# A change to a kernel

A Trainium2 kernel in Tile. Each change is traced through the code before it is run; then its result is given, and at the end why.

## The inputs

From the reference program:

~~~python
kernel_name = 'mk_gnn_resnorm_d1_gnn_r8_220b8f'
_drawn_inputs = setup_inputs
def setup_inputs(seed: int=0):
    np.random.seed(seed)
    _w = jnp.asarray
    def _rec_inputs():
        import jax
        import jax.numpy as jnp
        _gk = jax.random.key(seed)
        x = -0.0005121 + 1.001 * jax.random.normal(jax.random.fold_in(_gk, 1), (6250, 64), jnp.float32)
        _s = jax.random.randint(jax.random.fold_in(_gk, 2), (100000,), 0, 6250, jnp.int32)
        _d = jax.random.randint(jax.random.fold_in(_gk, 3), (100000,), 0, 6250, jnp.int32)
        _loop = jnp.arange(6250, dtype=jnp.int32)
        src = jnp.concatenate([_s, _d, _loop])
        dst = jnp.concatenate([_d, _s, _loop])
        _o = jnp.argsort(dst, stable=True)
        src = src[_o]
        dst = dst[_o]
        edge_attr_64 = -8.16379e-05 + 0.999858 * jax.random.normal(jax.random.fold_in(_gk, 11), (206250, 64), jnp.float32)
        return (x, src, dst, edge_attr_64)
    x, src, dst, edge_attr_64 = _rec_inputs()
    def _L0_gnn_setup():
        import jax, jax.numpy as jnp
        import numpy as np
        N = 6250
        EG = 200000
        IN = 64
        OUT = 64
        H = 4
        D = OUT // H
        key = jax.random.key(seed)
        ks = jax.random.split(key, 12)
        s = 1.0 / np.sqrt(IN)
        return {'x': jax.random.normal(ks[0], (N, IN), jnp.float32), 'edge_attr': jax.random.normal(ks[1], (EG, IN), jnp.float32), 'edge_index': jax.random.randint(ks[2], (2, EG), 0, N, jnp.int32), 'Wq': jax.random.uniform(ks[3], (OUT, IN), jnp.float32, -s, s), 'bq': jax.random.uniform(ks[4], (OUT,), jnp.float32, -s, s), 'Wk': jax.random.uniform(ks[5], (OUT, IN), jnp.float32, -s, s), 'bk': jax.random.uniform(ks[6], (OUT,), jnp.float32, -s, s), 'We': jax.random.uniform(ks[7], (OUT, IN), jnp.float32, -s, s), 'be': jax.random.uniform(ks[8], (OUT,), jnp.float32, -s, s), 'Wv': jax.random.uniform(ks[9], (OUT, IN), jnp.float32, -s, s), 'bv': jax.random.uniform(ks[10], (OUT,), jnp.float32, -s, s)}
    _L0_gnn_all = _L0_gnn_setup()
    _L0_gnn_in = {k: v for k, v in _L0_gnn_all.items() if k in ('Wq', 'bq', 'Wk', 'bk', 'We', 'be', 'Wv', 'bv')}
    del _L0_gnn_all
    return {'x': x, 'src': src, 'dst': dst, 'edge_attr_64': edge_attr_64, 'L0_gnn_Wq': _L0_gnn_in['Wq'], 'L0_gnn_bq': _L0_gnn_in['bq'], 'L0_gnn_Wk': _L0_gnn_in['Wk'], 'L0_gnn_bk': _L0_gnn_in['bk'], 'L0_gnn_We': _L0_gnn_in['We'], 'L0_gnn_be': _L0_gnn_in['be'], 'L0_gnn_Wv': _L0_gnn_in['Wv'], 'L0_gnn_bv': _L0_gnn_in['bv']}
def setup_inputs(seed=0):
    import zlib
    import numpy as np
    out = dict(_drawn_inputs(seed))
    spreads = {}
    factors = {'L0_gnn_bq': 2.919}
    for name, (base, spread) in spreads.items():
        noise = np.random.default_rng([zlib.crc32(name.encode()), seed]).standard_normal(out[name].shape)
        drawn = base * np.exp(spread * noise) if base else spread * noise
        out[name] = jnp.asarray(drawn.astype(out[name].dtype))
    for name, factor in factors.items():
        out[name] = (out[name] * factor).astype(out[name].dtype)
    return out
~~~

## The kernel

This version passes the check below. Parts that the changes do not touch are left out, as marked.

~~~python
from contextlib import ExitStack
import concourse.bass as bass
import concourse.tile as tile
from concourse import mybir
from concourse._compat import with_exitstack
F32 = mybir.dt.float32
BF16 = mybir.dt.bfloat16
I32 = mybir.dt.int32
AF = mybir.ActivationFunctionType
OP = mybir.AluOpType
AX = mybir.AxisListType
P = 128
N = 6250
C = 64
H = 4
D = C // H
E = 206250
T = -(-E // P)
G = 8
NG = -(-T // G)
STEPS = [(g, 2) for g in range(0, NG - 8, 2)] + [(g, 1) for g in range(NG - 8, NG)]
NS = len(STEPS)
NR2 = 112
LG = 2
RG = 16
NB = 50
NR = P * NB
RING = 8
STEP = 31
SLACK = 27
BATCHES = 16, 32, 47
KEYS = 26 * 8
W = 42
CB = 10
KVB = 5
XG = 4
THIRD = 5
TB = 4
PAD = N
SPARE = N + 1
TABLES = 4
BIG = N // P
REST = N - BIG * P
def tiles_of(g):
    return min(G, T - g * G)
def tiles_in(s):
    return sum(tiles_of(g) for g in groups_of(s))
def groups_of(s):
    return range(STEPS[s][0], STEPS[s][0] + STEPS[s][1])
LAST = NS - 8 - 1
def picks_in(s):
    return 0 <= s <= LAST
def picks_third(s):
    return picks_in(s) and s % THIRD == 0 and STEPS[s + 2][1] == 2
def is_picked(g, j):
    s = max(s for s in range(NS) if STEPS[s][0] <= g)
    return picks_in(s - 2) and g == groups_of(s)[-1] and j >= G - 2 - picks_third(s - 2)
ROWED = 6
ROWS = 8
COLUMN = 2 * G - 4
def is_rowed(s):
    return s % ROWED == 0 and 2 * ROWED <= s < NS - 8
def about_where(g):
    return STEP * g + g // 32
def layer_norm(nc, pool, acc, p, b):
    mean = pool.tile([P, b], F32, name="mean")[:p]
    nc.vector.tensor_reduce(mean, acc, axis=AX.X, op=OP.add)
    nc.vector.tensor_scalar(mean, mean, 1.0 / C, None, op0=OP.mult)
    nc.vector.tensor_sub(acc, acc, mean[:, :, None].to_broadcast([p, b, C]))
    sq = pool.tile([P, b, C], F32, name="sq")[:p]
    nc.scalar.activation(sq, acc, AF.Square)
    var = pool.tile([P, b], F32, name="var")[:p]
    nc.vector.tensor_reduce(var, sq, axis=AX.X, op=OP.add)
    nc.vector.tensor_scalar(var, var, 1.0 / C, 1e-5, op0=OP.mult, op1=OP.add)
    nc.scalar.activation(var, var, AF.Sqrt)
    nc.vector.reciprocal(var, var)
    nc.vector.tensor_mul(acc, acc, var[:, :, None].to_broadcast([p, b, C]))
@with_exitstack
def tile_gnn(ctx: ExitStack, tc: tile.TileContext, x, xT, wT, bias, beT, weT, eT, src, dst, dst_rows,
             src_rows, out):
    nc = tc.nc
    consts = ctx.enter_context(tc.tile_pool(name="consts", bufs=1))
    dram = ctx.enter_context(tc.tile_pool(name="dram", bufs=1, space=bass.MemoryType.DRAM))
    ctx.enter_context(tc.manual_schedule())
    kv_tab = dram.tile([NR, 2 * C], F32, name="kv_tab")
    q3_tab = dram.tile([NR, 3 * C], BF16, name="q3_tab")
    kv_v = kv_tab.rearrange("(p b) c -> p b c", p=P)
    q3_v = q3_tab.rearrange("(p b) (i c) -> p b i c", p=P, i=3)
    src_i = consts.tile([P, T], I32, name="src_i")
    dst_i = consts.tile([P, T], I32, name="dst_i")
    kvs = [consts.tile([P, 2 * G, 2 * C], F32, name=f"kv{i}") for i in range(KVB)]
    def kv_of(g):
        s = max(s for s in range(NS) if STEPS[s][0] <= g)
        j = (g - STEPS[s][0]) * G
        return kvs[s % KVB][:, j:j + G, :]
    diff = consts.tile([P, P], I32, name="diff")
    nc.gpsimd.iota(diff, pattern=[[1, P]], base=0, channel_multiplier=-1)
    col_i = consts.tile([P, P], I32, name="col_i")
    nc.gpsimd.iota(col_i, pattern=[[1, P]], base=0, channel_multiplier=0)
    row_i = consts.tile([P, 1], I32, name="row_i")
    nc.gpsimd.iota(row_i, pattern=[[0, 1]], base=0, channel_multiplier=1)
    ident = consts.tile([P, P], F32, name="ident")
    ident_b = consts.tile([P, P], BF16, name="ident_b")
    row = consts.tile([P, 1], F32, name="row")
    row3 = consts.tile([P, 1], F32, name="row3")
    row50 = consts.tile([P, P], F32, name="row50")
    block2 = consts.tile([P, NB, 2], BF16, name="block2")
    row_b = consts.tile([P, 1], BF16, name="row_b")
    minus_row3 = consts.tile([P, 1], F32, name="minus_row3")
    one_p = consts.tile([P, 1], F32, name="one_p")
    ones_b = consts.tile([3, P], BF16, name="ones_b")
    key = consts.tile([P, T, 2], BF16, name="key")
    key_i = consts.tile([P, KEYS], I32, name="key_i")
    base = consts.tile([2, NR2], I32, name="base")
    above = consts.tile([P, 7, 32], F32, name="above")
    below = consts.tile([P, 7, 32], F32, name="below")
    key_rows = consts.tile([NR2, 2, G * P], BF16, name="key_rows")
    n_wide = consts.tile([1, 1], I32, name="n_wide")
    we_sb = consts.tile([P, 2 * C], F32, name="we_sb")
    be_p = consts.tile([3, G, C], BF16, name="be_p")
    wkv = consts.tile([P, 2, 2 * C], F32, name="wkv")
    bkv_p = consts.tile([3, G // 2, 2 * C], BF16, name="bkv_p")
    parts = consts.tile([P, NB, 3, C], BF16, name="parts")
    be_all = consts.tile([P, C], F32, name="be_all")
    minus_b = consts.tile([P, P], BF16, name="minus_b")
    acc = consts.tile([P, RING, 4, C], F32, name="acc")
    loads = ctx.enter_context(tc.tile_pool(name="loads", bufs=4))
    windows = ctx.enter_context(tc.tile_pool(name="windows", bufs=8))
    ET, QW, at = {}, {}, {}
    def fetch_edges(q):
        lo, hi = q * LG * G // 2, min((q + 1) * LG * G, T) // 2
        et = loads.tile([P, LG * G // 2, P], F32, name="et")
        nc.sync.dma_start(et[:, :hi - lo, :], eT[:, lo:hi, :])
        for g in range(q * LG, min((q + 1) * LG, NG)):
            ET[g] = et[:, (g % LG) * G // 2:(g % LG + 1) * G // 2, :]
    def fetch_queries(g):
        if g % RG == 0:
            for i in range(2):
                _, vs = nc.values_load_multi_w_load_instructions(
                    base[i:i + 1, g // 2:(g + RG) // 2], engines=[mybir.EngineType.SP], min_val=0,
                    max_val=N, skip_runtime_bounds_check_because="the least of some destinations")
                for k, v in enumerate(vs):
                    at[g + 2 * k + i] = v
        QW[g] = windows.tile([3 * W, C], BF16, name="qw")
        nc.sync.dma_start(QW[g], q3_tab[bass.ds(at[g], W), :].rearrange("n (i c) -> (n i) c", i=3))
    with tc.tile_pool(name="nodes", bufs=1) as nodes, \
            tc.tile_pool(name="chunks", bufs=3) as chunks, \
            tc.tile_pool(name="npsum", bufs=4, space=bass.MemoryType.PSUM) as npsum:
        nc.vector.memset(acc, 0.0)
        about_i = nodes.tile([NG // 2, 2], I32, name="about_i")
        nc.gpsimd.iota(about_i, pattern=[[STEP, 2]], base=0, channel_multiplier=2 * STEP)
        from_i = nodes.tile([P, 7, 32], I32, name="from_i")
        nc.gpsimd.iota(from_i, pattern=[[32 * STEP + 1, 7], [STEP, 32]], base=P - SLACK,
                       channel_multiplier=0)
        block_i = nodes.tile([P, NB, 2], I32, name="block_i")
        nc.gpsimd.iota(block_i, pattern=[[1, NB], [0, 2]], base=0, channel_multiplier=0)
        over_i = nodes.tile([P, 6], I32, name="over_i")
        nc.gpsimd.iota(over_i, pattern=[[-16, 6]], base=-16, channel_multiplier=1)
        three_i = nodes.tile([P, W], I32, name="three_i")
        nc.gpsimd.iota(three_i, pattern=[[-3, W]], base=-3, channel_multiplier=1)
        src_x = nodes.tile([P, XG * G], I32, name="src_x")
        nc.scalar.dma_start(src_x, src[:, :XG * G])
        w_sb = nodes.tile([C + 1, 3 * C], F32, name="w_sb")
        nc.sync.dma_start(w_sb[:C, :], wT)
        nc.sync.dma_start(w_sb[C:C + 1, :], bias)
        xT_sb = nodes.tile([C + 1, NR], F32, name="xT_sb")
        rows_i = nodes.tile([NR2, 2, G * P], I32, name="rows_i")
        for i in range(NB // CB):
            s = slice(i * CB * P, (i + 1) * CB * P)
            (nc.scalar, nc.sync)[i % 2].dma_start(xT_sb[:C, s], xT[:, s])
            nc.vector.memset(xT_sb[C:C + 1, s], 1.0)
            if i == 0:
                nc.vector.tensor_scalar(w_sb[:, :C], w_sb[:, :C], 1.0 / D ** 0.5, None, op0=OP.mult)
        nc.vector.memset(wkv, 0.0)
        for i in range(2):
            nc.sync.dma_start(wkv[i * C:(i + 1) * C, i, :], wT[:, :2 * C])
        bkv = nodes.tile([3, 2 * C], F32, name="bkv")
        nc.sync.dma_start(bkv, bias[:, :2 * C].to_broadcast([3, 2 * C]))
        bkv_all = nodes.tile([P, 2 * C], F32, name="bkv_all")
        nc.sync.dma_start(bkv_all, bias[:, :2 * C].to_broadcast([P, 2 * C]))
        be_sb = nodes.tile([3, C], F32, name="be_sb")
        nc.sync.dma_start(be_sb, beT.to_broadcast([3, C]))
        nc.sync.dma_start(be_all, beT.to_broadcast([P, C]))
        nc.vector.memset(we_sb, 0.0)
        nc.sync.dma_start(we_sb[:C, :C], weT)
        nc.sync.dma_start(we_sb[C:, C:], weT)
        XS = [nodes.tile([P, G, C], F32, name=f"xs{g}") for g in range(XG)]
        for g in range(XG):
            for j in range(G):
                nc.gpsimd.indirect_dma_start(
                    out=XS[g][:, j, :], out_offset=None, in_=x[:, :],
                    in_offset=bass.IndirectOffsetOnAxis(ap=src_x[:, g * G + j:g * G + j + 1], axis=0))
        nc.vector.tensor_scalar(ident, diff, 0.0, None, op0=OP.is_equal)
        nc.vector.tensor_copy(ident_b, ident)
        nc.vector.tensor_copy(row, row_i)
        about = nodes.tile([NG // 2, 2], F32, name="about")
        nc.vector.tensor_copy(about, about_i)
        over = nodes.tile([P, 6], F32, name="over")
        nc.vector.tensor_scalar(over, over_i, -0.5, None, op0=OP.is_gt)
        more32 = nodes.tile([P, 1], F32, name="more32")
        nc.vector.tensor_reduce(more32, over, axis=AX.X, op=OP.add)
        nc.vector.tensor_scalar(about, about, more32[:NG // 2], None, op0=OP.add)
        three = nodes.tile([P, W], F32, name="three")
        nc.vector.tensor_scalar(three, three_i, -0.5, None, op0=OP.is_gt)
        nc.vector.tensor_reduce(row3, three, axis=AX.X, op=OP.add)
        nc.vector.tensor_scalar(row3, row3, 3.0, None, op0=OP.mult)
        nc.vector.tensor_scalar(minus_row3, row3, -1.0, None, op0=OP.mult)
        nc.vector.tensor_scalar(minus_b, ident, -1.0, None, op0=OP.mult)
        nc.vector.tensor_scalar(row50, col_i, float(NB), None, op0=OP.mult)
        nc.vector.tensor_copy(block2, block_i)
        nc.vector.tensor_copy(row_b, row_i)
        nc.vector.memset(one_p, 1.0)
        nc.vector.memset(ones_b, 1.0)
        def three_parts(out_, values, n, times):
            part = nodes.tile([3, n], BF16, name="part", bufs=2)
            mask = nodes.tile([3, 1], F32, name="mask", bufs=2)
            cut = nodes.tile([3, n], F32, name="cut", bufs=2)
            nc.vector.memset(cut, 0.0)
            for i in range(3):
                nc.vector.tensor_copy(part, values)
                nc.vector.tensor_scalar(mask, row[:3], float(i), None, op0=OP.is_equal)
                nc.vector.scalar_tensor_tensor(cut, part, mask, cut, op0=OP.mult, op1=OP.add)
                if i < 2:
                    nc.vector.tensor_sub(values, values, part)
            nc.vector.tensor_copy(out_, cut[:, None, :].to_broadcast([3, times, n]))
        def weights():
            nc.vector.tensor_scalar(wkv[:, :, :C], wkv[:, :, :C], 1.0 / D ** 0.5, None, op0=OP.mult)
            nc.vector.tensor_scalar(bkv[:, :C], bkv[:, :C], 1.0 / D ** 0.5, None, op0=OP.mult)
            nc.vector.tensor_scalar(bkv_all[:, :C], bkv_all[:, :C], 1.0 / D ** 0.5, None, op0=OP.mult)
            three_parts(bkv_p, bkv, 2 * C, G // 2)
        most = nodes.tile([NR2, 2], F32, name="most")
        least = nodes.tile([NR2, 2], F32, name="least")
        def destinations():
            turned = npsum.tile([2, NR2], F32, name="ps")
            nc.tensor.transpose(turned, least, ident[:NR2, :NR2])
            nc.vector.tensor_copy(base, turned)
            nc.vector.tensor_sub(most, most, least)
            nc.vector.tensor_scalar(most, most, W - 0.5, None, op0=OP.is_gt)
            off = nodes.tile([NG // 2, 2], F32, name="off")
# ... lines 240 to 244 left out
            wide = nodes.tile([NR2, 1], F32, name="wide")
            nc.vector.tensor_reduce(wide, most, axis=AX.X, op=OP.add)
            one = nodes.tile([NR2, 1], F32, name="one")
            nc.vector.memset(one, 1.0)
# ... lines 249 to 252 left out
        def masks():
            nc.vector.tensor_scalar(from_i, from_i, P - 1, None, op0=OP.bitwise_and)
            from_f = nodes.tile([P, 7, 32], F32, name="from_f")
            nc.vector.tensor_copy(from_f, from_i)
            nc.vector.tensor_scalar(above, from_f, row, None, op0=OP.is_le)
            nc.vector.tensor_scalar(below, from_f, row, None, op0=OP.is_gt)
        q3 = nodes.tile([P, NB, 3, C], BF16, name="q3")
        for i in range(NB // CB):
            bs = slice(i * CB, (i + 1) * CB)
            kv_sb = chunks.tile([P, CB, 2 * C], F32, name="kv_sb")
            for b in range(0, CB, 2):
                ps = npsum.tile([P, 2, 2 * C], F32, name="ps")
                for u in range(2):
                    c0 = (i * CB + b + u) * P
                    nc.tensor.matmul(ps[:, u, :], xT_sb[:, c0:c0 + P], w_sb[:, :2 * C], start=True,
                                     stop=True)
                nc.scalar.activation(kv_sb[:, b:b + 2, :], ps, AF.Copy)
            nc.sync.dma_start(kv_v[:, bs, :], kv_sb)
            if i == 0:
# ... lines 272 to 279 left out
        nc.vector.tensor_reduce(most, rows_i, axis=AX.X, op=OP.max)
        nc.vector.tensor_reduce(least, rows_i, axis=AX.X, op=OP.min)
        wide, one = destinations()
        late = []
        def rest_of_q():
            q, two = late.pop(0)
            nc.scalar.activation(q3[:, two, 1], q, AF.Copy)
            nc.vector.tensor_sub(q3[:, two, 2], q, q3[:, two, 1])
        for i in range(NB // CB):
            for b in range(0, CB, 2):
                two = slice(i * CB + b, i * CB + b + 2)
                ps = npsum.tile([P, 2, 2 * C], F32, name="ps")
# ... lines 292 to 307 left out
        pw = npsum.tile([1, 1], F32, name="ps")
# ... lines 309 to 312 left out
        def x_turned(g, h):
            tp = npsum.tile([P, 2, P], F32, name="tp", bufs=2)
            for u in range(2):
                j = 4 * h + 2 * u
                nc.tensor.transpose(tp[:, u, :], XS[g][:, j:j + 2, :].rearrange("p j c -> p (j c)"),
                                    ident)
            xe = nodes.tile([P, 2, P], F32, name="xe", bufs=2)
            nc.scalar.activation(xe, tp, AF.Copy)
            return xe
        def first_kv(g, h, xe):
            pv = npsum.tile([P, 4, 2 * C], F32, name="pv", bufs=2)
            for u in range(2):
                nc.tensor.matmul(pv[:, 2 * u:2 * u + 2, :], xe[:, u, :], wkv, start=True, stop=True)
            nc.vector.tensor_add(kv_of(g)[:, 4 * h:4 * h + 4, :], pv,
                                 bkv_all[:, None, :].to_broadcast([P, 4, 2 * C]))
        halves = []
        def parts_of_x(b):
            n = min(TB, NB - b)
            px = npsum.tile([P, 2, 2 * C], F32, name="ps").rearrange("p i (j c) -> p (i j) c", j=2)
            px = px[:, :n]
            for u in range(n):
                nc.tensor.transpose(px[:, u, :], xT_sb[:C, (b + u) * P:(b + u + 1) * P],
                                    ident[:C, :C])
            nc.scalar.activation(parts[:, b:b + n, 0], px, AF.Copy)
            nc.vector.tensor_sub(px, px, parts[:, b:b + n, 0])
            halves.append((px, b, n))
        def rest_of_x():
            px, b, n = halves.pop(0)
            nc.scalar.activation(parts[:, b:b + n, 1], px, AF.Copy)
            nc.vector.tensor_sub(parts[:, b:b + n, 2], px, parts[:, b:b + n, 1])
        order = [(g, h) for g in range(XG) for h in range(2)]
        blocks = list(range(0, NB, TB))
        xe = x_turned(*order[0])
        for i, gh in enumerate(order):
            following = x_turned(*order[i + 1]) if i + 1 < len(order) else None
            for b in blocks[2 * i:2 * i + 2]:
                parts_of_x(b)
            first_kv(*gh, xe)
            xe = following
            while halves:
                rest_of_x()
    def edge_values(pe, et, n, biased=False):
        if not biased:
            nc.tensor.matmul(pe[:, :n, :], ones_b, be_p[:, :n, :], start=True, stop=False,
                             skip_group_check=True)
        for u in range(n // 2):
            nc.tensor.matmul(pe[:, 2 * u:2 * u + 2, :], et[:, u, :], we_sb, start=False,
                             stop=u == n // 2 - 1, skip_group_check=True)
    def keys(t0):
        n = min(KEYS, T - t0)
        nc.vector.tensor_scalar(key_i[:, :n], dst_i[:, t0:t0 + n], P - 1, None, op0=OP.bitwise_and)
        nc.vector.tensor_copy(key[:, t0:t0 + n], key_i[:, :n, None].to_broadcast([P, n, 2]))
    def gather_kv(g, j):
        t = g * G + j
        nc.gpsimd.indirect_dma_start(
            out=kv_of(g)[:, j, :], out_offset=None, in_=kv_tab[:, :],
            in_offset=bass.IndirectOffsetOnAxis(ap=src_i[:, t:t + 1], axis=0))
    for g in range(XG, 2 * KVB - 2):
        for j in range(G):
            if not is_picked(g, j):
                gather_kv(g, j)
    rv = nc.values_load(n_wide[0:1, 0:1], min_val=0, max_val=NR2 * 4)
    with tc.If(rv == 0) as branch:
        with tc.tile_pool(name="work", bufs=2) as work, \
                tc.tile_pool(name="accp", bufs=1) as accp, \
                tc.tile_pool(name="fixed", bufs=1, space=bass.MemoryType.PSUM) as fixed, \
                tc.tile_pool(name="psum", bufs=1, space=bass.MemoryType.PSUM) as psum:
            TO, OH, PE, PQ, M3, PA = ({} for _ in range(6))
            small = fixed.tile([P, 4 * P], F32, name="small")
            col, *from_b = (small[:, i * C:(i + 1) * C].bitcast(BF16) for i in range(4))
            score_all = small[:, 4 * C:4 * C + 2 * G * H]
            pa = small[:, 5 * C:8 * C].rearrange("p (i c) -> p i c", i=3)
            nc.tensor.transpose(col, row_b[:, 0:1].to_broadcast([P, P]), ident_b)
            src_f = accp.tile([P, LAST + 1, 2], F32, name="src_f")
            full = NS - 8 - 2
# ... lines 388 to 391 left out
            for s in range(full, LAST + 1):
                t0 = STEPS[s + 2][0] * G + G - 2
                nc.vector.tensor_copy(src_f[:, s], src_i[:, t0:t0 + 2])
            thirds = [s for s in range(NS) if picks_third(s)]
            src_f3 = accp.tile([P, len(thirds)], F32, name="src_f3")
            t0 = (thirds[0] + 3) * 2 * G - 3
            nc.vector.tensor_copy(src_f3, src_i[:, t0:t0 + 2 * G * THIRD * (len(thirds) - 1) + 1:
                                                2 * G * THIRD])
            pick = fixed.tile([P, 4 * P], F32, name="pick")
            rows3 = pick[:, :6 * C].rearrange("p (k i c) -> p k i c", k=2, i=3)
            pe_all = fixed.tile([P, 2 * G, C], F32, name="pe")
            HOT, FAR, X, R3 = {}, {}, {}, {}
            def pairs(ap):
                return ap.rearrange("p (a b) -> p a b", b=2)
            def wanted(s, i):
                return picks_third(s) if i == 2 else picks_in(s)
            def sources(s, i):
                if wanted(s, i):
                    FAR[s, i] = work.tile([P, P], BF16, name="far", bufs=3)
                    nc.scalar.activation(FAR[s, i], row50, AF.Identity, scale=-1.0,
                                         bias=src_f3[:, thirds.index(s):][:, :1] if i == 2 else
                                         src_f[:, s, i:i + 1])
            def sources_turned(s, i):
                if wanted(s, i):
                    nc.tensor.transpose(from_b[i], FAR.pop((s, i)), ident_b)
            def blocks(h):
                return slice(h * NB // 2, (h + 1) * NB // 2)
            def hots(s, i, h):
                if wanted(s, i):
                    HOT[s, i, h] = work.tile([P, NB // 2, P], BF16, name="hot", bufs=5)
                    shape = [P, NB // 2, P // 2, 2]
                    nc.vector.tensor_tensor(
                        HOT[s, i, h].rearrange("p b (a c) -> p b a c", c=2),
                        pairs(from_b[i])[:, None].to_broadcast(shape),
                        block2[:, blocks(h), None, :].to_broadcast(shape), op=OP.is_equal)
            def picks(s, i, h):
                if wanted(s, i):
                    hot = HOT.pop((s, i, h))
                    if i == 2 and h == 0:
                        R3[s] = psum.tile([P, G, P], F32, name="pb")
                    to = (rows3[:, i] if i < 2 else
                          R3[s].rearrange("p g e -> p (g e)")[:, :3 * C].rearrange("p (i c) -> p i c", i=3))
                    for k in range(NB // 2):
                        b = h * NB // 2 + k
                        nc.tensor.matmul(to, hot[:, k, :], parts[:, b], start=b == 0,
                                         stop=b == NB - 1)
            def picked_third(s):
                if picks_third(s):
                    to = R3.pop(s).rearrange("p g e -> p (g e)")[:, :3 * C]
                    nc.vector.tensor_reduce(X[s][:, 0], to.rearrange("p (i c) -> p c i", i=3),
                                            axis=AX.X, op=OP.add)
            def picked(s):
                if picks_in(s):
                    X[s] = work.tile([P, 3, C], F32, name="xp")
                    nc.vector.tensor_reduce(X[s][:, 1:], rows3.rearrange("p k i c -> p k c i"),
                                            axis=AX.X, op=OP.add)
            def picked_turned(s):
                if picks_in(s):
                    room = psum.tile([P, G, P], F32, name="pb")
                    xe = work.tile([P, 2, P], F32, name="xe")
                    nc.tensor.transpose(room[:, 0, :], X[s][:, 1:].rearrange("p k c -> p (k c)"), ident)
                    if picks_third(s):
                        nc.tensor.transpose(room[:C, 1, :], X[s][:, 0], ident)
                    nc.scalar.activation(xe[:, 0], room[:, 0, :], AF.Copy)
                    if picks_third(s):
                        nc.scalar.activation(xe[:C, 1], room[:C, 1, :], AF.Copy)
                    X[s] = xe, room[:, 4:7, :]
            def picked_kv(s):
                if picks_in(s):
                    xe, kv = X.pop(s)
                    lo = 0 if picks_third(s) else 1
                    n = tiles_in(s + 2)
                    nc.tensor.matmul(kv[:, lo:], ones_b, bkv_p[:, lo:3], start=True, stop=False,
                                     skip_group_check=True)
                    nc.tensor.matmul(kv[:, 1:], xe[:, 0], wkv, start=False, stop=lo == 1,
                                     skip_group_check=True)
                    if lo == 0:
                        nc.tensor.matmul(kv[:, 0], xe[:C, 1], wkv[:C, 0], start=False, stop=True,
                                         skip_group_check=True)
                    nc.scalar.activation(kvs[(s + 2) % KVB][:, n - 3 + lo:n, :], kv[:, lo:], AF.Copy)
            def gather(s):
                for g in groups_of(s):
                    for j in range(tiles_of(g)):
                        if is_rowed(s) and (g - STEPS[s][0]) * G + j == COLUMN:
                            continue
                        if not is_picked(g, j):
                            gather_kv(g, j)
            RS, RK = {}, {}
            def fetch_rows(s):
                to = -(-(s + 3) // ROWED) * ROWED
                k = s - (to - 2 - ROWED)
                if not is_rowed(to):
                    return
                if k == 0:
                    RS[to] = work.tile([1, P], I32, name="rs")
                    t = STEPS[to][0] * G + COLUMN
                    nc.sync.dma_start(RS[to], src_rows[t:t + 1, :])
                    RK[to] = work.tile([P, 2 * C], F32, name="rk")
                for lo in range(k * P // ROWED // ROWS * ROWS, (k + 1) * P // ROWED // ROWS * ROWS, ROWS):
                    _, vs = nc.values_load_multi_w_load_instructions(
                        RS[to][:, lo:lo + ROWS], engines=[mybir.EngineType.SP], min_val=0, max_val=N,
                        skip_runtime_bounds_check_because="sources are nodes")
                    for i, v in enumerate(vs):
                        nc.sync.dma_start(RK[to][lo + i:lo + i + 1, :], kv_tab[bass.ds(v, 1), :])
            def rows_fetched(s):
                if is_rowed(s):
                    nc.scalar.activation(kvs[s % KVB][:, COLUMN, :], RK.pop(s), AF.Copy)
            def spread(g):
                pb = psum.tile([P, G, P], F32, name="pb")
                for b in range(0, tiles_of(g), 4):
                    nc.tensor.matmul(pb[:, b:b + 4, :],
                                     ident_b[:NR2, g // 2:g // 2 + 1].to_broadcast([NR2, P]),
                                     key_rows[:, g % 2, b * P:(b + 4) * P], start=True, stop=True)
                return pb
            def edges(s, k):
                g = STEPS[s][0] + k
                PE[s] = pe_all
                edge_values(PE[s][:, k * G:(k + 1) * G], ET[g], tiles_of(g), s > 0)
            def biases(s):
                n = tiles_in(s)
                nc.scalar.activation(pe_all[:, :n, :], be_all[:, None, :].to_broadcast([P, n, C]),
                                     AF.Copy)
            def onehot_rows(g, pb):
                n = tiles_of(g)
                TO[g] = work.tile([3 * W, G, P], BF16, name="to", bufs=4)
                nc.scalar.activation(TO[g][:, :n, :], pb[:3 * W, :n, :], AF.Square,
                                     bias=minus_row3[:3 * W])
            def onehot_rows_rest(g):
                n = tiles_of(g)
                nc.scalar.activation(TO[g][:, :n, :], TO[g][:, :n, :], AF.Relu, bias=one_p[:3 * W],
                                     scale=-1.0)
            def onehot_edges(s):
                n, t0 = tiles_in(s), STEPS[s][0] * G
                OH[s] = (work.tile([P, 2 * G, P], BF16, name="of") if s < NS - 1 else
                         work.tile([P, n, P], F32, name="last_of", bufs=1))
                shape = [P, n, P // 2, 2]
                nc.vector.tensor_tensor(OH[s].rearrange("p t (a c) -> p t a c", c=2)[:, :n],
                                        pairs(col)[:, None].to_broadcast(shape),
                                        key[:, t0:t0 + n, None, :].to_broadcast(shape),
                                        op=OP.is_equal)
            def queries(s):
                PQ[s] = psum.tile([P, 2 * G, C], F32, name="pq")
                for g in groups_of(s):
                    for j in range(tiles_of(g)):
                        nc.tensor.matmul(PQ[s][:, (g - STEPS[s][0]) * G + j, :], TO[g][:, j, :], QW[g],
                                         start=j == 0, stop=j == tiles_of(g) - 1,
                                         skip_group_check=True)
            def products(s):
                n = tiles_in(s)
                prod = work.tile([P, 2 * G, C], F32, name="prod", bufs=1)
                nc.vector.tensor_mul(prod[:, :n, :], kvs[s % KVB][:, :n, :C], PQ[s][:, :n, :])
                nc.vector.tensor_mul(prod[:, :n, :], prod[:, :n, :], PE[s][:, :n, :])
                return prod
            def scores(s, prod):
                n = tiles_in(s)
                if s < NS - 1:
                    score = score_all[:, :n * H].rearrange("p (g h) -> p g h", h=H)
                else:
                    score = work.tile([P, n, H], F32, name="last_score", bufs=1)
                nc.vector.tensor_reduce(score, prod[:, :n, :].rearrange("p g (h d) -> p g h d", h=H),
                                        axis=AX.X, op=OP.add)
                nc.vector.tensor_scalar(score, score, -5.0, 5.0, op0=OP.max, op1=OP.min)
                nc.scalar.activation(score, score, AF.Exp)
                return score
            def message(s, score):
                n = tiles_in(s)
                if s < NS - 1:
                    M3[s] = work.tile([P, 2 * G, 3, C], BF16, name="msg3")
                    msg = PQ[s]
                else:
                    msg = M3[s] = work.tile([P, n, C], F32, name="last_msg", bufs=1)
                nc.vector.tensor_mul(msg[:, :n, :].rearrange("p g (h d) -> p g h d", h=H),
                                     kvs[s % KVB][:, :n, C:].rearrange("p g (h d) -> p g h d", h=H),
                                     score[:, :, :, None].to_broadcast([P, n, H, D]))
                if s < NS - 1:
                    nc.scalar.activation(M3[s][:, :n, 0, :], msg[:, :n, :], AF.Copy)
                return msg
            def minus(s, msg, i):
                n = tiles_in(s)
                for lo in range(0, n, G):
                    hi = min(n, lo + G)
                    nc.tensor.matmul(msg[:, lo:hi, :], minus_b, M3[s][:, lo:hi, i, :], start=False,
                                     stop=True, skip_group_check=True)
                nc.scalar.activation(M3[s][:, :n, i + 1, :], msg[:, :n, :], AF.Copy)
            def sums(s):
                n = tiles_in(s)
                PA[s] = pa if s < NS - 1 else pa[:, 0, :]
                for j in range(n):
                    nc.tensor.matmul(PA[s], OH[s][:, j, :], M3[s][:, j], start=j == 0, stop=j == n - 1)
            def mask_of(mask, s):
                g = STEPS[s][0]
                return mask[:, g // 32, g % 32:g % 32 + 1]
            def first_row(s):
                return about_where(STEPS[s][0]) - SLACK
            def add(s):
                b = first_row(s) // P
                for k, mask in ((b, above), (b + 1, below)):
                    if 0 <= k < BIG + 1:
                        slot = acc[:, k % RING, :3]
                        nc.vector.scalar_tensor_tensor(slot, PA[s], mask_of(mask, s), slot,
                                                       op0=OP.mult, op1=OP.add)
            B = BIG + 1
            y = accp.tile([P, B, C], F32, name="y")
            stats = accp.tile([P, B, 2], F32, name="stats")
            rstd = accp.tile([P, B], F32, name="rstd")
# ... lines 597 to 600 left out
            def close(b):
                slot = acc[:, b % RING]
                nc.vector.tensor_reduce(y[:, b, :], slot.rearrange("p i c -> p c i"), axis=AX.X,
                                        op=OP.add)
                if b + RING < B:
                    nc.vector.memset(slot[:, :3], 0.0)
                    n = P if b + RING < BIG else REST
                    nc.sync.dma_start(slot[:n, 3], x[(b + RING) * P:(b + RING) * P + n, :])
            def spreads(b):
                six = work.tile([P, 6], F32, name="six")
                nc.vector.bn_stats(six, y[:, b, :])
                nc.vector.bn_aggr(stats[:, b, :], six)
            def roots(lo, hi):
                nc.vector.tensor_scalar(rstd[:, lo:hi], stats[:, lo:hi, 1], 1e-5, None, op0=OP.add)
                nc.scalar.activation(rstd[:, lo:hi], rstd[:, lo:hi], AF.Sqrt)
            def scales(lo, hi):
                nc.vector.reciprocal(rstd[:, lo:hi], rstd[:, lo:hi])
            def norm(b):
                nc.vector.tensor_scalar(y[:, b, :], y[:, b, :], stats[:, b, 0:1], rstd[:, b:b + 1],
                                        op0=OP.subtract, op1=OP.mult)
                n = P if b < BIG else REST
                nc.sync.dma_start(out[b * P:b * P + n, :], y[:n, b, :])
            def last_add(s):
                nc.vector.scalar_tensor_tensor(y[:, B - 1, :], PA[s], mask_of(above, s), y[:, B - 1, :],
                                               op0=OP.mult, op1=OP.add)
            closed, scaled, normed = 0, 0, 0
            sources(0, 0)
# ... lines 628 to 640 left out
            for s in range(NS):
                more = s + 1 < NS
                for g in groups_of(s):
                    if g % LG == 0 and g + 2 * LG < NG:
                        fetch_edges(g // LG + 2)
                if s + 2 < NS:
                    for g in groups_of(s + 2):
                        fetch_queries(g)
                fetch_rows(s)
                nexts = list(groups_of(s + 1)) if more else []
                if s:
                    sums(s - 1)
                sources_turned(s, 1)
                sources_turned(s + 1, 0)
                sources_turned(s, 2)
                prod = products(s)
                picked(s - 1)
                picked_third(s - 1)
                if more:
                    onehot_rows(nexts[0], spread(nexts[0]))
                picks(s, 0, 0)
                score = scores(s, prod)
                if more:
                    biases(s + 1)
                    onehot_rows_rest(nexts[0])
                if more and s:
                    add(s - 1)
                msg = message(s, score)
                if not more:
                    add(s - 1)
                    break
                if s + KVB - 1 < NS:
                    gather(s + KVB - 1)
                if nexts[1:]:
                    onehot_rows(nexts[1], spread(nexts[1]))
# ... lines 676 to 687 left out
                sources(s + 1, 1)
                sources(s + 2, 0)
                sources(s + 1, 2)
                if more:
                    rows_fetched(s + 1)
                    if nexts[0] * G % KEYS == 0:
                        keys(nexts[0] * G)
                    onehot_edges(s + 1)
                    queries(s + 1)
                picks(s, 1, 1)
                for h in range(2):
                    hots(s, 2, h)
                for h in range(2):
                    picks(s, 2, h)
                for h in range(2):
                    hots(s + 1, 0, h)
                if more:
                    while closed < B - 2 and due[closed] <= s:
                        close(closed)
                        spreads(closed)
                        closed += 1
                    if closed in BATCHES and closed > scaled:
                        roots(scaled, closed)
                        scales(scaled, closed)
                        scaled = closed
                    for _ in range(3):
                        if normed < scaled:
                            norm(normed)
                            normed += 1
# ... lines 717 to 729 left out
    with branch.Else():
        sums = [dram.tile([NR, C], F32, name=f"sums{i}") for i in range(TABLES)]
        with tc.tile_pool(name="gconsts", bufs=1) as gc, \
                tc.tile_pool(name="gloads", bufs=3) as loads, \
                tc.tile_pool(name="ggath", bufs=3) as gath, \
                tc.tile_pool(name="gwork", bufs=2) as work, \
                tc.tile_pool(name="gpsum", bufs=2, space=bass.MemoryType.PSUM) as psum:
            zeros = gc.tile([P, NB * C], F32, name="zeros")
# ... lines 738 to 740 left out
            q_tab = dram.tile([NR, C], F32, name="q_tab")
            q_sb = gc.tile([P, NB, C], F32, name="q_sb")
            parts = gc.tile([P, NB, 3, C], BF16, name="parts")
# ... lines 744 to 747 left out
            upto = gc.tile([P, P], F32, name="upto")
            nc.vector.tensor_scalar(upto, diff, 0.0, None, op0=OP.is_le)
            spare = gc.tile([P, 1], F32, name="spare")
            nc.vector.tensor_scalar(spare, row, float(SPARE), None, op0=OP.add)
            dst_f = gc.tile([P, T], F32, name="dst_f")
            nc.vector.tensor_copy(dst_f, dst_i)
            dst_s = gc.tile([P, T], F32, name="dst_s")
            nc.vector.tensor_scalar(dst_s, dst_f, spare, None, op0=OP.subtract)
            ET, Q, AGG, IDX = {}, {}, {}, {}
            def load(g):
                n = tiles_of(g) // 2
                ET[g] = loads.tile([P, G // 2, P], F32, name="get")
                nc.sync.dma_start(ET[g][:, :n, :], eT[:, g * G // 2:g * G // 2 + n, :])
            def gather(g, j):
                if j == 0:
                    Q[g] = gath.tile([P, G, C], F32, name="gq")
                t = g * G + j
                if g >= 2 * KVB - 2 or is_picked(g, j):
                    gather_kv(g, j)
                nc.gpsimd.indirect_dma_start(
                    out=Q[g][:, j, :], out_offset=None, in_=q_tab[:, :],
                    in_offset=bass.IndirectOffsetOnAxis(ap=dst_i[:, t:t + 1], axis=0))
            def scatter(g, j):
                nc.gpsimd.indirect_dma_start(
                    out=sums[(g * G + j) % TABLES][:, :],
                    out_offset=bass.IndirectOffsetOnAxis(ap=IDX[g][:, j:j + 1], axis=0),
                    in_=AGG[g][:, j, :], in_offset=None, compute_op=OP.add)
            def compute(g):
                n = tiles_of(g)
                t0 = g * G
                same = work.tile([P, G, P], F32, name="same")
                count = work.tile([P, G], F32, name="count")
                for b in range(n // 4):
                    pb = psum.tile([P, 4, P], F32, name="gpb")
                    for i in range(4):
                        t = t0 + 4 * b + i
                        nc.tensor.transpose(pb[:, i, :], dst_f[:, t:t + 1].to_broadcast([P, P]), ident)
                    for i in range(4):
                        j = 4 * b + i
# ... lines 787 to 789 left out
                rows = work.tile([P, G], F32, name="rows")
                nc.vector.scalar_tensor_tensor(rows[:, :n], count[:, :n], 1.0, dst_s[:, t0:t0 + n],
                                               op0=OP.is_equal, op1=OP.mult)
                IDX[g] = work.tile([P, G], I32, name="idx", bufs=3)
                nc.vector.tensor_scalar(IDX[g][:, :n], rows[:, :n], spare, None, op0=OP.add)
                pe = psum.tile([P, G, C], F32, name="gpe")
                edge_values(pe, ET[g], n)
                prod = work.tile([P, G, C], F32, name="gprod")
                nc.vector.tensor_mul(prod[:, :n, :], kv_of(g)[:, :n, :C], Q[g][:, :n, :])
                nc.vector.tensor_mul(prod[:, :n, :], prod[:, :n, :], pe[:, :n, :])
                score = work.tile([P, G, H], F32, name="gscore")
                nc.vector.tensor_reduce(score[:, :n, :],
                                        prod[:, :n, :].rearrange("p g (h d) -> p g h d", h=H),
                                        axis=AX.X, op=OP.add)
                nc.vector.tensor_scalar(score[:, :n, :], score[:, :n, :], -5.0, 5.0,
                                        op0=OP.max, op1=OP.min)
                nc.scalar.activation(score[:, :n, :], score[:, :n, :], AF.Exp)
                AGG[g] = work.tile([P, G, C], F32, name="agg", bufs=2)
                msg = work.tile([P, G, C], F32, name="gmsg")
# ... lines 809 to 811 left out
                pa = psum.tile([P, G, C], F32, name="gpa")
# ... lines 813 to 829 left out
        with tc.tile_pool(name="last", bufs=1) as last:
            B = BIG + 1
            def both(move, side, ap):
                move(side[:, :BIG, :], ap[:P * BIG, :].rearrange("(p n) c -> p n c", p=P))
                move(side[:REST, BIG, :], ap[P * BIG:N, :])
            acc = last.tile([P, B, C], F32, name="gacc")
            nc.vector.memset(acc[:, BIG, :], 0.0)
            both(nc.sync.dma_start, acc, x)
            for i, s in enumerate(sums):
                part = last.tile([P, B, C], F32, name="part", bufs=2)
# ... lines 840 to 845 left out
def kernel(x, src, dst, edge_attr_64, L0_gnn_Wq, L0_gnn_bq, L0_gnn_Wk, L0_gnn_bk,
# ... lines 847 to 850 left out
    def padded(a, n, value=0):
        a = np.asarray(a)
        return np.concatenate([a, np.full((n - a.shape[0], *a.shape[1:]), value, a.dtype)])
    def whole(a):
        return np.ascontiguousarray(np.asarray(a))
# ... lines 856 to 871 left out
    args = [nc.dram_tensor(n, a.shape, mybir.dt.from_np(a.dtype), kind="ExternalInput").ap()
            for n, a in arrays.items()]
    args.append(nc.dram_tensor("out", (N, C), F32, kind="ExternalOutput").ap())
# ... lines 875 to 878 left out
~~~

## The check

Each version is built for the chip and then run in the instruction-level simulator with its race detector on. The run must end, and the outputs must be finite and agree with the reference within bounds. A version can fail by a data race, a semaphore race, a deadlock, NaN or inf, wrong values, a read of memory that it has not written, or a refusal by the build. The simulator fills memory that was never written with NaN and refuses most reads of bytes that still belong to an earlier tile. Tile gives a tile its slot at its first write; tiles of one tag take their slots in the order in which the code first writes them, while other ready work may be reordered; a deadlock over slots is found when the kernel is built.

## Change 1, to the kernel above

~~~diff
--- before.py
+++ after.py
@@ -34,7 +34,7 @@
 CB = 10
 KVB = 5
 XG = 4
-THIRD = 5
+THIRD = 4
 TB = 4
 PAD = N
 SPARE = N + 1
@@ -176,7 +176,7 @@
             nc.sync.dma_start(wkv[i * C:(i + 1) * C, i, :], wT[:, :2 * C])
         bkv = nodes.tile([3, 2 * C], F32, name="bkv")
         nc.sync.dma_start(bkv, bias[:, :2 * C].to_broadcast([3, 2 * C]))
-        bkv_all = nodes.tile([P, 2 * C], F32, name="bkv_all")
+        bkv_all = consts.tile([P, 2 * C], F32, name="bkv_all")
         nc.sync.dma_start(bkv_all, bias[:, :2 * C].to_broadcast([P, 2 * C]))
         be_sb = nodes.tile([3, C], F32, name="be_sb")
         nc.sync.dma_start(be_sb, beT.to_broadcast([3, C]))
@@ -435,40 +435,42 @@
                         b = h * NB // 2 + k
                         nc.tensor.matmul(to, hot[:, k, :], parts[:, b], start=b == 0,
                                          stop=b == NB - 1)
-            def picked_third(s):
-                if picks_third(s):
-                    to = R3.pop(s).rearrange("p g e -> p (g e)")[:, :3 * C]
-                    nc.vector.tensor_reduce(X[s][:, 0], to.rearrange("p (i c) -> p c i", i=3),
-                                            axis=AX.X, op=OP.add)
             def picked(s):
                 if picks_in(s):
-                    X[s] = work.tile([P, 3, C], F32, name="xp")
-                    nc.vector.tensor_reduce(X[s][:, 1:], rows3.rearrange("p k i c -> p k c i"),
-                                            axis=AX.X, op=OP.add)
+                    X[s] = [work.tile([P, 3, 2, C], BF16, name="xp")]
+                    nc.scalar.activation(X[s][0].rearrange("p i k c -> p k i c"), rows3, AF.Copy)
+                if picks_third(s):
+                    X[s].append(work.tile([P, 3, C], BF16, name="xp3"))
+                    nc.scalar.activation(X[s][1].rearrange("p i c -> p (i c)"),
+                                         R3.pop(s).rearrange("p g e -> p (g e)")[:, :3 * C], AF.Copy)
             def picked_turned(s):
                 if picks_in(s):
                     room = psum.tile([P, G, P], F32, name="pb")
                     xe = work.tile([P, 2, P], F32, name="xe")
-                    nc.tensor.transpose(room[:, 0, :], X[s][:, 1:].rearrange("p k c -> p (k c)"), ident)
+                    for i in range(3):
+                        nc.tensor.matmul(room[:, 0, :], X[s][0][:, i].rearrange("p k c -> p (k c)"),
+                                         ident_b, start=i == 0, stop=i == 2)
                     if picks_third(s):
-                        nc.tensor.transpose(room[:C, 1, :], X[s][:, 0], ident)
+                        for i in range(3):
+                            nc.tensor.matmul(room[:C, 1, :], X[s][1][:, i], ident_b, start=i == 0,
+                                             stop=i == 2)
                     nc.scalar.activation(xe[:, 0], room[:, 0, :], AF.Copy)
                     if picks_third(s):
                         nc.scalar.activation(xe[:C, 1], room[:C, 1, :], AF.Copy)
                     X[s] = xe, room[:, 4:7, :]
             def picked_kv(s):
                 if picks_in(s):
-                    xe, kv = X.pop(s)
+                    xe, kv = X[s]
+                    nc.tensor.matmul(kv[:, 1:], xe[:, 0], wkv, start=True, stop=True)
+                    if picks_third(s):
+                        nc.tensor.matmul(kv[:, 0], xe[:C, 1], wkv[:C, 0], start=True, stop=True)
+            def picked_bias(s):
+                if picks_in(s):
+                    kv = X.pop(s)[1]
                     lo = 0 if picks_third(s) else 1
                     n = tiles_in(s + 2)
-                    nc.tensor.matmul(kv[:, lo:], ones_b, bkv_p[:, lo:3], start=True, stop=False,
-                                     skip_group_check=True)
-                    nc.tensor.matmul(kv[:, 1:], xe[:, 0], wkv, start=False, stop=lo == 1,
-                                     skip_group_check=True)
-                    if lo == 0:
-                        nc.tensor.matmul(kv[:, 0], xe[:C, 1], wkv[:C, 0], start=False, stop=True,
-                                         skip_group_check=True)
-                    nc.scalar.activation(kvs[(s + 2) % KVB][:, n - 3 + lo:n, :], kv[:, lo:], AF.Copy)
+                    nc.vector.tensor_add(kvs[(s + 2) % KVB][:, n - 3 + lo:n, :], kv[:, lo:],
+                                         bkv_all[:, None, :].to_broadcast([P, 3 - lo, 2 * C]))
             def gather(s):
                 for g in groups_of(s):
                     for j in range(tiles_of(g)):
@@ -653,9 +655,8 @@
                 sources_turned(s, 1)
                 sources_turned(s + 1, 0)
                 sources_turned(s, 2)
+                picked(s - 1)
                 prod = products(s)
-                picked(s - 1)
-                picked_third(s - 1)
                 if more:
                     onehot_rows(nexts[0], spread(nexts[0]))
                 picks(s, 0, 0)
@@ -697,10 +698,14 @@
                 picks(s, 1, 1)
                 for h in range(2):
                     hots(s, 2, h)
+                if picks_third(s):
+                    picked_bias(s - 1)
                 for h in range(2):
                     picks(s, 2, h)
                 for h in range(2):
                     hots(s + 1, 0, h)
+                if not picks_third(s):
+                    picked_bias(s - 1)
                 if more:
                     while closed < B - 2 and due[closed] <= s:
                         close(closed)
~~~

### Trace

1. The diff, hunk by hunk.
- `THIRD` 5 to 4: changes `picks_third`, `is_picked`, `thirds` and the `src_f3` stride.
- `bkv_all` moves from `nodes` to `consts` (512 B per partition).
- `picked_third` goes. `picked` copies `rows3` and `R3` into the bf16 tiles "xp" and "xp3" on ScalarE.
- `picked_turned`: the transposes become three accumulating bf16 matmuls into `room` (tag "pb").
- `picked_kv`: the bias matmul goes, and both matmuls have `start=True`. The new `picked_bias` adds `bkv_all` on VectorE, reads `room`, and writes `kvs[(s + 2) % KVB]`.
- Loop: `picked(s - 1)` comes before `products(s)`, and `picked_bias(s - 1)` comes late in step s.

2. Constants. T = ceil(206250/128) = 1612 and NG = 202. `range(0, 194, 2)` gives 97 double steps, plus 8 single steps, so NS = 105 and LAST = 96. Steps 0..96 are double. `picks_third(s)` needs s+2 ≤ 96, so thirds = 0, 4, ..., 92, which is 24 entries. In `src_f3`, t0 = 3·16−3 = 45 with stride 64, so the last index is 45+64·23 = 1517 < 1612. For third s the tile is (s+2)·16+13 = 45+16s, which matches. `is_picked` gives j ≥ 5 in the second group, column 13. `COLUMN` = 12 stays separate. The gathers use the same `is_picked` in both branches, so the index sets agree.

3. Does the bf16 copy lose precision? `rows3` holds a one-hot selection of `parts`, which are bf16 values, so each fp32 result is exactly a bf16 number. Out `p k i c` has shape [P,2,3,C], equal to `rows3`. `X[s][0][:, i]` is a contiguous (k c) run of 128. A matmul with `ident_b` as the moving operand yields lhsT.T, and three accumulations sum the parts in fp32. That is the old reduce followed by the old transpose. Both operands are bf16 in SBUF, and the output is fp32 in PSUM.

4. Written-bits in `room`. The tile is [P,8,128] fp32, two banks: g 0..3 and g 4..7. The group on `room[:, 0]` finishes at i = 2 before the `room[:C, 1]` group starts. The Trainium skill, "PSUM — Partial Sum Buffer", states that a first matmul clears bits and not data, and that matmuls complete in program order. Column block 0 therefore keeps its sum, and block 1 accumulates after its own start. In bank 1, `kv[:, 1:]` (g 5..6, 256 columns) and `kv[:, 0]` (g 4) are single start/stop matmuls on disjoint columns, so both results stand.

5. Bias. `bkv_all` is loaded by DMA and scaled in `weights()`, the same scaling as `bkv`, and `first_kv` already reads it. In `consts` it outlives `nodes`. The add has one PSUM tensor input and one SBUF input, which is legal on VectorE. For s = 95 and 96, n = 8, lo = 1, and columns 6..7 match `is_picked`.

6. Is `kvs[(s+1) % KVB]` written before it is read? `picked_bias(s - 1)` in step s writes the buffer of step s+1, and `products(s + 1)` comes in the next trip. The previous user, step s−4, was traced long before. The last pick, 96, is handled in step 97, before the `break` at 104. For s = 0, `picks_in(-1)` is false.

7. The lifetime of `room` in the single "pb" slot. The pool has `bufs=1`. The PSUM budget is `small` 1, `pick` 1, `pe` 2, "pb" 2 and "pq" 2, which is 8 banks, so "pb" has one slot. The last reader of `room` is now `picked_bias`. Any "pb" tile first written between `picked_turned(s - 1)` and `picked_bias(s - 1)` must wait for that add. The calls of `picked_turned` and `picked_kv` are not printed. They lie in lines 628–640, 676–687 or 717–729, and for `X.pop` to find a tuple they must precede `picked_bias` in the trip, so the only left-out place inside the loop is 676–687. Both printed `spread` calls precede that block. After it, the printed "pb" allocation is `R3[s]` in `picks(s, 2, 0)`.
- s = 4 (third): `picked_bias(3)` is placed before `picks(4, 2, h)`, so `room` is read before `R3[4]` is first written. On VectorE, `hots(4,2,h)` precede the add. They need `from_b[2]` and "hot" slots, not "pb".
- s = 5: `picks(5,2,h)` does nothing, and `picked_bias(4)` runs before the next trip's `spread`.

8. The lifetime of `R3`. `R3[4]` is written at the end of step 4 and read by `picked(4)` in step 5, before `spread(nexts[0])`. On ScalarE that copy precedes `onehot_rows`, which reads the next "pb" tile. The order is consistent.

9. Cycles through "hot" (`bufs=5`). In a third step, `hots(s,2,0..1)` are written while their readers `picks(s,2,h)` wait for the add. The earlier hot tiles (s,0,·) and (s,1,·) are consumed by `picks(s,1,1)`, traced before and independent of "pb". At most four of these plus two new tiles compete for five slots. The oldest is released by `picks(s,0,0)`, early in the step. The add needs `picked_kv` on TensorE, which is issued before `picks(s,1,1)`. Every wait points backward in program order. In a non-third step, `hots(s+1,0,h)` precede the add. With five slots they need only tiles freed by picks already issued.

10. `rows3` reuse. `picked(s - 1)` reads it after `picks(s-1,1,1)` and before `picks(s,0,0)` overwrites it with `start=b == 0`. These are accesses to the tile `pick`, tracked by Tile. The k=0 and k=1 groups keep their old order. On ScalarE the new copies follow `sources`/`rows_fetched` of the last step and precede `onehot_rows`. They wait only on earlier matmuls. The bank holding `pick` is touched by TensorE and ScalarE only through tracked accesses.

11. Pools. "xp" is 768 B × 2, the same size as before. "xp3" adds 384 B × 2, `bkv_all` 512 B, and `src_f3` 20 B (thirds were 0..90, 19 entries, now 24). The growth is about 1.3 KiB, and the total cannot be formed from the printed lines. "xp3" is read in the same step as it is written. `bkv_p` is still filled, with no printed reader left.

12. Group checks. `skip_group_check` is dropped in `picked_kv`, and each new group opens and closes before the next one in that bank begins. No two groups interleave.

13. Weighing. The values are equivalent, the indices agree for THIRD = 4, and no fault was followed to a failure. The riskiest new access is the late read of `room` in the single "pb" slot. It is closed by `if picks_third(s): picked_bias(s - 1)` standing before `picks(s, 2, h)`. The remaining risks are SBUF space and a "pb" use in the unprinted lines. The forecast is a pass.

Verdict before the run: it passes the check (chance of passing: 77 in 100).

### Result

The version passed the check.

## Why change 1 passed

A near version deadlocked:

~~~text
DeadlockException: Deadlock detected!
  line 880, in kernel: with tile.TileContext(nc) as tc:
~~~

From that version to this one:

~~~diff
--- before.py
+++ after.py
@@ -177,5 +177,5 @@
         bkv = nodes.tile([3, 2 * C], F32, name="bkv")
         nc.sync.dma_start(bkv, bias[:, :2 * C].to_broadcast([3, 2 * C]))
-        bkv_all = nodes.tile([P, 2 * C], F32, name="bkv_all")
+        bkv_all = consts.tile([P, 2 * C], F32, name="bkv_all")
         nc.sync.dma_start(bkv_all, bias[:, :2 * C].to_broadcast([P, 2 * C]))
         be_sb = nodes.tile([3, C], F32, name="be_sb")
~~~

The fragile place is the lifetime of `bkv_all`. Before the change its last printed reader was `first_kv`, inside the `with tc.tile_pool(name="nodes", bufs=1)` block, so `nodes.tile` was safe. The new `picked_bias` reads it in `nc.vector.tensor_add(kvs[(s + 2) % KVB]...)` for picks 0 to 96, under `tc.If(rv == 0)`, after `nodes` has closed. The line `bkv_all = consts.tile([P, 2 * C], F32, name="bkv_all")` keeps this right, because `consts` stays open for the whole kernel.

The deciding rule is that a tile's bytes are released only after its last access, read or write; here that is the read in `picked_bias`. It follows from Tile's release of tiles, the code and the one-line diff of the near version; the message does not say it.

The near version differs only in that line and got `Deadlock detected!` at `with tile.TileContext(nc) as tc:`. The message names no pair. The likely cycle is that `work` or `accp`, opened after `nodes`, needs those bytes, their release waits for `picked_bias`, and `picked_bias` waits on `picked_kv`, which needs `work` tiles. That build gave no program, so nothing reached a chip.

The second tight spot is the single "pb" slot. `if picks_third(s): picked_bias(s - 1)` reads `room` before `picks(s, 2, h)` first writes `R3[s]`; no run of the opposite order is shown. The simulator pass settles nothing about the chip.

The trace in hindsight. Step 5 closed the risk that the near version exposes, in one line: "In `consts` it outlives `nodes`". It did not say that the alternative deadlocks, and step 13 ranked the "pb" slot first instead. The counts hold: NS = 105, LAST = 96, 24 thirds against 19, last index 1517, 8 banks, growth 768 + 512 + 20 = 1300 B.

Steps 7, 9 and 11 rested on the left-out calls of `picked_turned` and `picked_kv`, and step 5 on the left-out call of `weights()`. Step 12 rested on a guess about the group check. The pass settles these, along with SBUF space and any unprinted "pb" use.

To carry over. When a change gives an existing tile a new reader later in the kernel, check that the tile's pool is still open at that reader. Here the same tile left in the closed pool `nodes` gave a deadlock at build.
